# A change to a kernel

A Trainium2 kernel in raw Bass. Each change is traced through the code before it is run; then its result is given, and at the end why.

## The inputs

From the reference program:

~~~python
kernel_name = 'mk_recurrent_d1_jaxref_r2_9886c4'
_drawn_inputs = setup_inputs
def setup_inputs(seed: int=0):
    np.random.seed(seed)
    _w = jnp.asarray
    def _L0_attn_setup():
        import jax, jax.numpy as jnp
        import numpy as np
        D_MODEL = 512
        NUM_HEADS = 16
        HEAD_DIM = D_MODEL // NUM_HEADS
        THETA = 10000.0
        B, T = (4, 1024)
        def _cos_sin(seq_len, head_dim, theta):
            freqs = 1.0 / theta ** (jnp.arange(0, head_dim, 2, dtype=jnp.float32) / head_dim)
            t = jnp.arange(seq_len, dtype=jnp.float32)
            angles = jnp.outer(t, freqs)
            return jnp.concatenate([jnp.cos(angles), jnp.sin(angles)], axis=-1)
        def _apply_rope(x, cos_sin):
            x1 = x[..., 0::2]
            x2 = x[..., 1::2]
            half = x.shape[-1] // 2
            cos = cos_sin[:, :half]
            sin = cos_sin[:, half:]
            out = jnp.stack([x1 * cos - x2 * sin, x1 * sin + x2 * cos], axis=-1)
            return out.reshape(x.shape)
        key = jax.random.key(seed)
        k1, k2, k3 = jax.random.split(key, 3)
        x = jax.random.normal(k1, (B, T, D_MODEL), dtype=jnp.float32)
        W_qkv = jax.random.normal(k2, (3 * D_MODEL, D_MODEL), dtype=jnp.float32) * D_MODEL ** (-0.5)
        W_out = jax.random.normal(k3, (D_MODEL, D_MODEL), dtype=jnp.float32) * D_MODEL ** (-0.5)
        return {'x': x, 'W_qkv': W_qkv, 'W_out': W_out}
    _L0_attn_in = _L0_attn_setup()
    def _L0_ffn_setup():
        import jax, jax.numpy as jnp
        import numpy as np
        EMBED = 512
        NUM_EXPERTS = 8
        TOP_K = 2
        key = jax.random.key(seed)
        ks = jax.random.split(key, 6)
        scale = EMBED ** (-0.5)
        return {'x': jax.random.normal(ks[0], (4, 2048, EMBED), jnp.float32), 'router_w': jax.random.normal(ks[1], (EMBED, NUM_EXPERTS), jnp.float32) * scale, 'router_b': jnp.zeros((NUM_EXPERTS,), jnp.float32), 'we_gate': jax.random.normal(ks[2], (NUM_EXPERTS, EMBED, EMBED), jnp.float32) * scale, 'we_up': jax.random.normal(ks[3], (NUM_EXPERTS, EMBED, EMBED), jnp.float32) * scale, 'we_down': jax.random.normal(ks[4], (NUM_EXPERTS, EMBED, EMBED), jnp.float32) * scale}
    _L0_ffn_in = _L0_ffn_setup()
    _d = {'L0_attn_x': _L0_attn_in['x'], 'L0_attn_W_qkv': _L0_attn_in['W_qkv'], 'L0_attn_W_out': _L0_attn_in['W_out'], 'L0_ffn_router_w': _L0_ffn_in['router_w'], 'L0_ffn_router_b': _L0_ffn_in['router_b'], 'L0_ffn_we_gate': _L0_ffn_in['we_gate'], 'L0_ffn_we_up': _L0_ffn_in['we_up'], 'L0_ffn_we_down': _L0_ffn_in['we_down']}
    _x0 = _d['L0_attn_x']
    _d['L0_attn_x'] = jax.random.normal(jax.random.fold_in(jax.random.key(seed), 1), (4, 2048, 512), dtype=_x0.dtype)
    del _x0
    return _d
def setup_inputs(seed=0):
    import zlib
    import numpy as np
    out = dict(_drawn_inputs(seed))
    spreads = {'L0_ffn_router_b': (0.0, 0.643)}
    factors = {}
    for name, (base, spread) in spreads.items():
        noise = np.random.default_rng([zlib.crc32(name.encode()), seed]).standard_normal(out[name].shape)
        drawn = base * np.exp(spread * noise) if base else spread * noise
        out[name] = jnp.asarray(drawn.astype(out[name].dtype))
    for name, factor in factors.items():
        out[name] = (out[name] * factor).astype(out[name].dtype)
    return out
~~~

## The kernel

This version passes the check below. Parts that the changes do not touch are left out, as marked.

~~~python
import concourse.bass as bass
from concourse import mybir
from contextlib import ExitStack
B, T, D = 4, 2048, 512
H, DH = 16, 32
E = 8
P = 128
NTOK = B * T
KD = D // P
CH = 512
TPC = CH // P
NCH = NTOK // CH
CPB = T // CH
NT = NTOK // P
QUAD = P // DH
NG = H // QUAD
NIT = B * NG
BLK = 256
NBLK = 2 * NTOK // BLK + E
NSLOT = NBLK * BLK
# ... lines 21 to 23 left out
SCALE = 1.0 / float(DH) ** 0.5
EPS = 1e-5
UP = 1
PASSES = ((0, 0), (0, 1), (1, 0))
def build(nc, x, wqkvT, woutT, rwT, rb, wg, wu, wd, cos, sin, cmask, cmaskT, identb, ident, cst, out):
    f32, f32r, bf16 = mybir.dt.float32, mybir.dt.float32r, mybir.dt.bfloat16
# ... lines 30 to 33 left out
    qk_d = [dram("qT_parts", (B * H, 2, DH, T), f32), dram("kT_parts", (B * H, 2, DH, T), f32)]
    v_d = dram("v_rows", (NTOK, D), f32)
    xn_d = dram("xn_rows", (NTOK, D), f32)
    attn_d = dram("attnT", (NIT, P, T), f32)
    xs_d = dram("sorted_rows", (NSLOT, D), f32)
    ys_d = dram("expert_rows", (NSLOT, D), f32)
    top = ExitStack()
    def scope(ctx, stage, sems=None):
        def sb(name, shape, dt):
            return ctx.enter_context(nc.sbuf_tensor(f"{stage}_{name}", shape, dt))
        def ps(name):
            return ctx.enter_context(nc.psum_tensor(f"{stage}_{name}", [P, 512], f32))
        def sem(name):
            s = ctx.enter_context(nc.semaphore(f"{stage}_{name}"))
            if sems is not None:
                sems.append(s)
            return s
        return sb, ps, sem
    with top:
        sb, _, _ = scope(top, "kept")
        ident_sb = sb("ident_sb", [P, P], f32)
        logits = sb("logits", [P, NT, E], f32)
        pos = sb("pos", [P, 2, NT], i32)
        wts = sb("wts", [P, 2, NT], f32)
# ... lines 58 to 65 stand in the diff
    f32, f32r = mybir.dt.float32, mybir.dt.float32r
    ALU, ACT = mybir.AluOpType, mybir.ActivationFunctionType
    OC = 3 * D
    with ExitStack() as ctx:
        sems = []
        sb, ps, sem = scope(ctx, "project", sems)
# ... lines 72 to 74 left out
        cos_sb = sb("cos_sb", [P, T], f32)
        sin_sb = sb("sin_sb", [P, T], f32)
        with ExitStack() as c2:
            sb2, _, sem2 = scope(c2, "split")
# ... lines 79 to 82 left out
            block = c2.enter_context(nc.Block())
            @block.sync
            def _(sp):
                sp.dma_start(wraw[:, :, :], wqkvT.rearrange("(k p) o -> p k o", p=P)).then_inc(loaded, 16)
                sp.dma_start(rwraw[:, :, :], rwT.rearrange("(k p) e -> p k e", p=P)).then_inc(loaded, 16)
                sp.dma_start(rb_sb[:, :], rb).then_inc(loaded, 16)
                sp.dma_start(cos_sb[:, :], cos).then_inc(loaded, 16)
                sp.dma_start(sin_sb[:, :], sin).then_inc(loaded, 16)
                sp.dma_start(ident_sb[:, :], ident).then_inc(loaded, 16)
            @block.vector
            def _(dve):
                dve.wait_ge(loaded, 6 * 16)
                nc.vector.tensor_copy(rw[0][:, :, :], rwraw[:, :, :]).then_inc(high, 1)
                for k in range(KD):
                    nc.vector.tensor_copy(w[0][:, k, :], wraw[:, k, :]).then_inc(high, 1)
                dve.wait_ge(high, 1)
                nc.vector.tensor_tensor(rw[1][:, :, :], rwraw[:, :, :], rw[0][:, :, :].bitcast(f32),
                                        ALU.subtract).then_inc(low, 1)
                for k in range(KD):
                    dve.wait_ge(high, k + 2)
                    nc.vector.tensor_tensor(w[1][:, k, :], wraw[:, k, :], w[0][:, k, :].bitcast(f32),
                                            ALU.subtract).then_inc(low, 1)
                dve.wait_ge(low, KD + 1)
# ... lines 106 to 112 left out
        xT = [[sb(f"xT{n}_part{m}", [P, KD, CH], f32r) for m in range(2)] for n in range(2)]
        prod = sb("rope_products", [P, 2, 2, 2, CH], f32)
        rot = sb("rotated", [P, 2, CH], f32)
        rot_p = [sb(f"rotated_part{m}", [P, 2, 2, CH], f32r) for m in range(2)]
        v_sb = sb("v_sb", [P, TPC, D], f32)
        lt = sb("logitsT", [E, 2, CH], f32)
# ... lines 119 to 133 left out
        block = ctx.enter_context(nc.Block())
        NPAIR = 4
        def chunks(b):
            for j in range(CPB):
                yield b * CPB + j, j, b + (j + 1) // CPB, (j + 1) % CPB
        def rows(array, c):
            return array[bass.ds((c % NCH) * CH, CH), :].rearrange("(t p) d -> p t d", p=P)
        @block.sync
        def _(sp):
            for s in sems:
                sp.sem_inc(s, UP)
            for c in range(2):
                sp.dma_start(xin[c][:, :, :], rows(x, c)).then_inc(x_in[c], 16)
            with sp.Fori(0, B) as b:
                for c, j, _, _ in chunks(b):
                    sp.wait_ge(normed, (c + 1) * TPC + UP)
                    sp.sem_inc(moved_on, 1)
                    sp.dma_start(xin[j % 2][:, :, :], rows(x, c + 2)).then_inc(x_in[j % 2], 16)
                    for r in range(NPAIR):
                        q, m = c * NPAIR + r, r % 2
                        sp.wait_ge(r_hi, q * 2 + 2 + UP)
                        sp.sem_inc(moved_on, 1)
                        sp.wait_ge(r_lo[0], q + 1 + UP)
                        sp.sem_inc(moved_on, 1)
                        sp.wait_ge(r_lo[1], q + 1 + UP)
                        sp.sem_inc(moved_on, 1)
                        z, g = r // 2, r % 2
                        for part in range(2):
                            for h in range(2):
                                dst = qk_d[z][bass.ds(b * H + g * (H // 2), H // 2), part,
                                              h * (DH // 2):(h + 1) * (DH // 2), j * CH:(j + 1) * CH]
                                sp.dma_start(dst, rot_p[part][:, m, h, :].bitcast(f32)).then_inc(qk_out[m], 16)
            for n in range(2):
                sp.wait_ge(x_in[n], (NCH // 2 + 1) * 16 + UP)
                sp.wait_ge(qk_out[n], NCH * 2 * 64 + UP)
        @block.vector
        def _(dve):
            nc.vector.memset(eps[:, :], EPS).then_inc(eps_set, 1)
            def statistics(c, b, j):
# ... lines 173 to 177 left out
                dve.sem_inc(passed, 1)
# ... lines 179 to 229 left out
        def _(pool):
            with pool.Fori(0, B) as b:
                for c, j, _, _ in chunks(b):
                    for r in range(NPAIR):
                        q, m = c * NPAIR + r, r % 2
                        pool.wait_ge(r_hi, q * 2 + UP)
                        pool.wait_ge(r_lo[0], q + UP)
                        pool.wait_ge(r_lo[1], q + UP)
                        pool.wait_ge(prods, q * 4 + 3 + UP)
                        nc.gpsimd.tensor_tensor(rot[:, 0, :], prod[:, m, 0, 0, :], prod[:, m, 1, 0, :],
                                                ALU.subtract).then_inc(rots, 1)
                        pool.wait_ge(prods, q * 4 + 4 + UP)
                        nc.gpsimd.tensor_tensor(rot[:, 1, :], prod[:, m, 0, 1, :], prod[:, m, 1, 1, :],
                                                ALU.add).then_inc(rots, 1)
                        pool.wait_ge(r_hi, q * 2 + 1 + UP)
                        nc.gpsimd.tensor_tensor(rot_p[1][:, m, 0, :], rot[:, 0, :],
                                                rot_p[0][:, m, 0, :].bitcast(f32), ALU.subtract).then_inc(r_lo[0], 1)
        @block.scalar
        def _(act):
# ... lines 249 to 252 left out
            def store_rows(c, j):
                act.wait_ge(normed, (c + 1) * TPC + UP)
                act.dma_start(rows(xn_d, c), xn[j % 2][:, :, :]).then_inc(xn_out[j % 2], 16)
# ... lines 256 to 266 left out
            with act.Fori(0, B) as b:
                for c, j, b1, j1 in chunks(b):
# ... lines 269 to 275 left out
                    act.dma_start(rows(v_d, c), v_sb[:, :, :]).then_inc(v_out, 16)
# ... lines 277 to 293 left out
        @block.tensor
        def _(pe):
            def turn(c, j, k):
# ... lines 297 to 302 left out
                for t in range(TPC):
                    last = nc.tensor.transpose(tp[k % 2][:, t * P:(t + 1) * P],
                                               xn[j % 2][:, t, k * P:(k + 1) * P], ident_sb[:, :])
# ... lines 306 to 308 left out
            with pe.Fori(0, B) as b:
                for c, j, b1, j1 in chunks(b):
# ... lines 311 to 313 left out
                    for t in range(TPC):
                        pe.wait_ge(v_cp, c * TPC + max(0, t - 1) + UP)
                        for m, (k, (a, w2)) in enumerate([(k, p) for k in range(KD) for p in PASSES]):
# ... lines 317 to 320 left out
                    for m, (k, (a, w2)) in enumerate([(k, p) for k in range(KD) for p in PASSES]):
# ... lines 322 to 324 left out
                    for r in range(NPAIR):
                        for h in range(2):
                            pe.wait_ge(prods, (c * NPAIR + (r - 1 if r >= 2 else 0)) * 4 + UP)
                            col = (2 * r + h) * P
                            for m, (k, (a, w2)) in enumerate([(k, p) for k in range(KD) for p in PASSES]):
# ... lines 330 to 332 left out
                            if (r, h) == (0, 1):
                                pe.wait_ge(lt_cp, c + 1 + UP)
                                pe.sem_inc(passed, 1)
                                for u in range(TPC):
                                    last = nc.tensor.transpose(vp[0][:, u * E:(u + 1) * E],
                                                               lt[:, n, u * P:(u + 1) * P], ident_sb[0:E, 0:E])
# ... lines 339 to 343 left out
C_LESS = C_RUN + E * NT
C_ONE = C_LESS + P
C_THR = C_ONE + P
C_ROW = C_THR + RB
C_BLK = C_ROW + 2
C_SEL = C_BLK + NBLK
C_ALL = C_SEL + DH
def constants():
    import numpy as np
    c = np.zeros((P, C_ALL), np.float32)
    p = np.arange(P)
    c[:, C_IOTA:C_IOTA + E] = np.arange(E) - E
    run = np.ones((E, NT), np.float32)
    run[:, 0] = 0
    c[:, C_RUN:C_LESS] = run.reshape(-1)
    c[:, C_LESS:C_ONE] = p[:, None] < p[None, :]
    c[:, C_ONE:C_THR] = 1
    c[:, C_THR:C_ROW] = BLK * np.arange(RB)
    c[:, C_ROW:C_BLK] = p[:, None] + P * np.arange(2)
# ... lines 363 to 369 stand in the diff
        sb, ps, sem = scope(ctx, "route")
        cs = sb("consts", [P, C_ALL], f32)
        t3 = sb("tmp3", [P, NT, E], f32)
        m3 = sb("masked_logits", [P, NT, E], f32)
        hot = [sb(f"onehot{n}", [P, NT, E], f32) for n in range(2)]
        best = sb("best", [P, 2, NT], f32)
        idx = sb("first_index", [P, NT], f32)
        ex = sb("exp_difference", [P, NT], f32)
        both = sb("chosen", [P, E, NT], f32)
        upto = sb("chosen_up_to", [P, E, NT], f32)
        row = sb("row_of_choice", [P, E, NT], f32)
# ... lines 381 to 393 left out
        posf = sb("row_float", [P, 2, NT], f32)
        bc = sb("block_compare", [1, NBLK, E], f32)
        be = sb("block_expert", [1, NBLK], f32)
        cnt = ps("count_psum")
        got, step, counted, expd = sem("constants_in"), sem("dve_step"), sem("counted"), sem("exp_done")
        moved_on = sem("moved_on")
        block = ctx.enter_context(nc.Block())
        less, ones = cs[:, C_LESS:C_ONE], cs[:, C_ONE:C_THR]
        def per_expert(ap, n):
            return ap.rearrange("p (e o) -> p e o", o=1).to_broadcast([P, E, n])
# ... lines 404 to 409 stand in the diff
            done = [0]
            def link(ins):
                done[0] += 1
                ins.then_inc(step, 1)
                dve.wait_ge(step, done[0])
            v = nc.vector
            iota = cs[:, C_IOTA:C_RUN].rearrange("p (o e) -> p o e", o=1).to_broadcast([P, NT, E])
            dve.wait_ge(got, 16)
            for n, src in enumerate((logits, m3)):
                link(v.tensor_reduce(best[:, n, :], src[:, :, :], AX, ALU.max))
                top = best[:, n, :].rearrange("p (t o) -> p t o", o=1).to_broadcast([P, NT, E])
                link(v.tensor_tensor(t3[:, :, :], src[:, :, :], top, ALU.is_equal))
# ... lines 422 to 425 left out
                first = idx[:, :].rearrange("p (t o) -> p t o", o=1).to_broadcast([P, NT, E])
                link(v.tensor_tensor(hot[n][:, :, :], iota, first, ALU.is_equal))
                if n == 0:
                    link(v.scalar_tensor_tensor(out=m3[:, :, :], in0=hot[0][:, :, :], scalar=-3.0e38,
                                                in1=logits[:, :, :], op0=ALU.mult, op1=ALU.add))
# ... lines 431 to 433 left out
            link(v.tensor_scalar(wts[:, 1, :], ex[:, :], 1.0, None, ALU.add))
            link(v.reciprocal(wts[:, 0, :], wts[:, 1, :]))
            link(v.tensor_tensor(wts[:, 1, :], ex[:, :], wts[:, 0, :], ALU.mult))
# ... lines 437 to 440 left out
            link(v.tensor_copy(total[:, :], upto[:, :, NT - 1]))
# ... lines 442 to 447 left out
            link(v.tensor_tensor_scan(nbe[:, :], ones[:, 0:E], nb[:, :], 0.0, ALU.mult, ALU.add))
# ... lines 449 to 452 left out
            link(v.tensor_tensor(row[:, :, :], row[:, :, :], per_expert(rest[:, :], NT), ALU.add))
# ... lines 454 to 457 left out
            link(v.tensor_copy(pos[:, :, :], posf[:, :, :]))
# ... lines 459 to 461 left out
            link(v.tensor_tensor_scan(rest_to[:, :], ones[:, 0:E], rest[:, :], 0.0, ALU.mult, ALU.add))
# ... lines 463 to 474 left out
            link(v.tensor_copy(padpos[:, :], inside[:, :, :].rearrange("p e h -> p (e h)")))
            blk = cs[0:1, C_BLK:C_SEL].rearrange("p (i o) -> p i o", o=1).to_broadcast([1, NBLK, E])
# ... lines 477 to 480 left out
            link(v.tensor_copy(blk_e[:, :], be[:, :]))
        @block.scalar
        def _(act):
            act.wait_ge(step, marks["diff"])
            nc.scalar.activation(ex[:, :], ex[:, :], ACT.Exp).then_inc(expd, 1)
        @block.tensor
        def _(pe):
            pe.wait_ge(step, marks["total"])
            nc.tensor.matmul(cnt[:, 0:E], less, total[:, :], start=True, stop=True)
            nc.tensor.matmul(cnt[:, E:2 * E], ones, total[:, :], start=True, stop=True).then_inc(counted, 1)
def attention_plan():
    units = [(c, h) for c in range(CPB) for h in range(QUAD)]
# ... lines 493 to 501 left out
    for n, (c, h) in enumerate(units):
# ... lines 503 to 505 left out
        for kb in range(nkb):
            plan.append(("T", n, kb))
# ... lines 508 to 532 left out
    release(clock)
    plan += rest[:len(rest) // 2]
    release(clock + V_LAG)
    plan += rest[len(rest) // 2:]
    release(clock + 100)
# ... lines 538 to 551 stand in the diff
        ring = {"S": "s", "M": "t", "T": "t", "F": "t"}.get(step[0])
        for key in (step[0], ring):
            if key:
                at[key, step] = count.get(key, 0)
                count[key] = at[key, step] + 1
    NS, NTS, NV, NA, NZ, NU = count["s"], count["t"], count["T"], count["A"], count["Z"], len(units)
    def sums_of(n):
        return 2 * units[n][0] + TPC
    def steps(it, part):
        for kind, n, k in part:
            yield it + n // NU, (kind, n % NU, k)
    with ExitStack() as ctx:
# ... lines 564 to 572 stand in the diff
        of = sb("o_sum", [P, CH], f32)
        zf = sb("z_sum", [P, CPB, CH], f32)
        ot = sb("attn_out", [P, CPB, CH], f32)
        mx = sb("piece_max", [P, 2, TPC, CPB], f32)
# ... lines 577 to 586 stand in the diff
        zero = sb("zero_rows", [P, D], f32)
# ... lines 588 to 595 stand in the diff
        m4_done, m_hi, m_rest, m_mid, m_done = (sem("row_max_done"), sem("neg_max_high"), sem("neg_max_rest"),
                                                sem("neg_max_middle"), sem("neg_max_low"))
        o_cp, z_cp, inverted = sem("o_copied"), sem("z_copied"), sem("sums_inverted")
        ot_done, ot_out = sem("attn_out_done"), sem("attn_stored")
        idx_in, zeroed = sem("index_in"), sem("zeroed")
        x_in, sc_out, pads_out = sem0("xn_tile_in"), sem0("scattered"), sem0("pads_out")
        moved_on, passed = sem("moved_on"), sem("passed")
        block = ctx.enter_context(nc.Block())
        def after(it, per, step, key):
            return it * per + at[key, step] + 1 + UP
        def ring_free(it, per, index, size):
            return it * per + max(0, index - size + 1) + UP
        @block.sync
        def _(sp):
# ... lines 610 to 635 stand in the diff
                    nxt = (it + 1) % NIT
                    for c in range(CPB):
                        last = ("T", units.index((c, QUAD - 1)), TPC * (c + 1) - 1)
                        sp.wait_ge(t_full, after(it, NTS, last, "t"))
                        sp.sem_inc(moved_on, 1)
# ... lines 641 to 648 stand in the diff
                                     ot[:, c, :]).then_inc(ot_out, 16)
            sp.wait_ge(ot_out, NIT * CPB * 16 + UP)
            for n in range(2):
                sp.wait_ge(kv_in[n], (NIT // 2 + (n == 0)) * 64 + UP)
                sp.wait_ge(q_in[n], (NIT * 2 + 1) * 48 + UP)
        def sum_of_pair(index):
            _, n, k = next(s for s in plan if s[0] == "A" and at["A", s] == index)
            return "Z", n, k
        @block.gpsimd
        def _(pool):
            nc.gpsimd.memset(zero[:, :], 0.0).then_inc(zeroed, 1)
            pool.wait_ge(zeroed, 1 + UP)
            with pool.Fori(0, NIT) as it:
                for step in plan:
                    kind, n, k = step
                    if kind == "A":
                        a, b = at["T", ("T", n, 2 * k)], at["T", ("T", n, 2 * k + 1)]
                        mine = at["A", step]
                        pool.wait_ge(t_used, after(it, NTS, ("T", n, 2 * k + 1), "t"))
# ... lines 668 to 674 left out
                    elif kind == "O":
                        pool.wait_ge(t_used, after(it, NTS, ("F", n, 0), "t"))
                        pool.wait_ge(inverted, (it * CPB + n + 1) * 4 + UP)
                        pool.wait_ge(ot_out, it * CPB * 16 + UP)
                        nc.gpsimd.tensor_tensor(ot[:, n, :], of[:, :], zf[:, n, :], ALU.mult).then_inc(ot_done, 1)
                    elif kind == "X":
                        tile, phase = it * FT + n // 4, n % 4
                        if phase == 0:
                            pool.dma_start(xrow[:, :], xn_d[bass.ds(tile * P, P), :]).then_inc(x_in, 16)
                            nc.gpsimd.tensor_copy(place[:, :],
                                                  pos[:, :, bass.ds(tile, 1)].rearrange("p c o -> p (c o)"))\
                                .then_inc(idx_in, 1)
                            if n == 0:
                                nc.gpsimd.tensor_copy(pad_place[:, :], padpos[:, bass.ds(it, 1)]).then_inc(idx_in, 1)
                        elif phase == 1:
                            pool.wait_ge(idx_in, it * (FT + 1) + n // 4 + 2 + UP)
                            pool.wait_ge(x_in, (tile + 1) * 16)
                            pool.sem_inc(passed, 1)
                            for m in range(2):
                                nc.gpsimd.indirect_dma_start(
                                    xs_d[:, :], bass.IndirectOffsetOnAxis(ap=place[:, m:m + 1], axis=0),
                                    xrow[:, :], None, bounds_check=NSLOT - 1).then_inc(sc_out, 16)
                            if n == 1:
                                nc.gpsimd.indirect_dma_start(
                                    xs_d[:, :], bass.IndirectOffsetOnAxis(ap=pad_place[:, 0:1], axis=0),
                                    zero[:, :], None, bounds_check=NSLOT - 1).then_inc(pads_out, 16)
                        elif phase == 3:
                            pool.wait_ge(sc_out, (tile + 1) * 32)
                            pool.sem_inc(passed, 1)
                            if n == 3:
                                pool.wait_ge(pads_out, (it + 1) * 16)
# ... lines 706 to 717 stand in the diff
                    if kind == "S":
                        c = units[n][0]
                        t, piece = k
                        w = CH if piece < c else (t + 1) * P
# ... lines 722 to 733 left out
                        elif part is plan:
                            dve.wait_ge(t_full, after(it - 1, NTS, ("M", n - 2 + NU, 0), "t"))
                        dve.wait_ge(m4_done, done)
                        nc.vector.tensor_scalar(parts[:, :, KQ], m4[:, n % 2, :], -1.0, None, ALU.mult)\
                            .then_inc(m_hi, 1)
                        dve.wait_ge(m_hi, done)
                        nc.vector.scalar_tensor_tensor(out=rest[:, n % 2, :], in0=m4[:, n % 2, :], scalar=-1.0,
                                                       in1=parts[:, :, KQ], op0=ALU.mult, op1=ALU.subtract)\
                            .then_inc(m_rest, 1)
                        dve.wait_ge(m_rest, done)
                        nc.vector.tensor_copy(parts[:, :, KQ + 1], rest[:, n % 2, :]).then_inc(m_mid, 1)
                        dve.wait_ge(m_mid, done)
                        nc.vector.tensor_tensor(parts[:, :, KQ + 2], rest[:, n % 2, :], parts[:, :, KQ + 1],
                                                ALU.subtract).then_inc(m_done, 1)
                    elif kind == "R":
                        dve.wait_ge(z_cp, it * NU + (n + 1) * QUAD + UP)
                        cols = slice(k * P, (k + 1) * P)
                        nc.vector.reciprocal(zf[:, n, cols], zf[:, n, cols]).then_inc(inverted, 1)
            run(0, first)
            with dve.Fori(0, NIT) as i:
                run(i, plan)
        @block.scalar
        def _(act):
            def run(base, part):
                for it, step in steps(base, part):
                    kind, n, k = step
                    c = units[n][0]
                    if kind == "T":
                        nv = at["T", step]
                        off = max(0, k - TPC * c) * P
                        before = next((s for s in plan if s[0] == "T" and at["T", s] == nv - PR), None)
                        if before is None:
                            act.wait_ge(z_done, it * NZ + UP)
                        else:
                            _, bn, bk = before
# ... lines 769 to 775 left out
                        nc.scalar.activation(pt[:, nv % PR, 0:CH - off], tp_[at["t", step] % TR][:, 0:CH - off],
                                             ACT.Exp, scale=SCALE).then_inc(t_used, 1)
                    elif kind == "M":
                        c, h = units[n]
                        act.wait_ge(t_full, after(it, NTS, step, "t"))
                        nc.scalar.activation(qt[c % 2][KQ:KM, h, :], tp_[at["t", step] % TR][KQ:KM, :], ACT.Copy)\
                            .then_inc(t_used, 1)
                    elif kind == "F":
                        act.wait_ge(ot_done, (it + 1) * CPB + n + UP)
# ... lines 785 to 795 left out
                    elif kind == "C":
                        h = units[n][1]
                        if h == 0:
                            act.wait_ge(ot_done, it * CPB + c + 1 + UP)
                        act.wait_ge(z_done, after(it, NZ, ("Z", n, sums_of(n) - 1), "Z"))
                        for t in range(TPC):
                            cols = slice(t * P, (t + 1) * P)
                            last = nc.scalar.activation(zf[h * DH:(h + 1) * DH, c, cols],
                                                        z_ps[t * DH:(t + 1) * DH, cols], ACT.Copy)
                        last.then_inc(z_cp, 1)
            run(0, first)
            with act.Fori(0, NIT) as i:
# ... lines 808 to 815 stand in the diff
                    it, mine = 2 * turns + half + ahead, (half + ahead) % 2
                    kk, vv = kt[mine], vt[mine]
                    step = (kind, n, k)
                    c, h = units[n]
                    if kind == "S":
                        t, piece = k
                        if (t, piece, n) == (0, 0, 0):
                            pe.wait_ge(kv_in[mine], (turns + (half + ahead) // 2 + 1) * 64 + UP)
                        if (t, piece, h) == (0, 0, 0):
                            pe.wait_ge(q_in[c % 2], (it * 2 + c // 2 + 1) * 48 + UP)
                        w = CH if piece < c else (t + 1) * P
                        pe.wait_ge(s_used, ring_free(it, NS, at["s", step], SR))
                        dst = sp_[at["s", step] % SR]
                        if piece == c:
                            nc.tensor.matmul(dst[:, w - P:w], idb[:, :], mask[:, :], start=True, stop=False,
                                             skip_group_check=True)
                        nc.tensor.matmul(dst[:, 0:w], qt[c % 2][0:KQ, h, t * P:(t + 1) * P],
                                         kk[0:KQ, h, piece * CH:piece * CH + w], start=piece < c, stop=True,
                                         skip_group_check=True).then_inc(s_full, 1)
                    elif kind == "M":
                        pe.wait_ge(m_done, it * NU + n + 1 + UP)
                        pe.wait_ge(t_used, ring_free(it, NTS, at["t", step], TR))
                        for t in range(TPC):
                            last = nc.tensor.matmul(tp_[at["t", step] % TR][:, t * P:(t + 1) * P],
                                                    mneg[n % 2][:, t, :], idb[:, :], start=True, stop=True)
                        last.then_inc(t_full, 1)
                    elif kind == "T":
# ... lines 843 to 846 left out
                        dst = tp_[at["t", step] % TR]
                        diag = k >= TPC * c
                        if diag:
                            nc.tensor.matmul(dst[:, 0:P], idb[:, :], maskT[:, :], start=True, stop=False,
                                             skip_group_check=True)
                        nc.tensor.matmul(dst[:, 0:CH - off], kk[0:KM, h, k * P:(k + 1) * P],
                                         qt[c % 2][0:KM, h, off:CH], start=not diag, stop=True,
                                         skip_group_check=True).then_inc(t_full, 1)
                    elif kind == "V":
                        pe.wait_ge(t_used, after(it, NTS, ("T", n, k), "t"))
                        off = max(0, k - TPC * c) * P
                        g = k % QUAD
                        dst = o_ps
                        if k == 0:
                            pe.wait_ge(o_cp, it * NU + n + UP)
                            if c == 0:
                                nc.tensor.matmul(dst[:, :], zb[:, 0:P], zb[:, :], start=True, stop=False,
                                                 skip_group_check=True)
                        nc.tensor.matmul(dst[g * DH:(g + 1) * DH, off:CH], vv[:, k, h * DH:(h + 1) * DH],
                                         pt[:, at["T", ("T", n, k)] % PR, 0:CH - off], start=c > 0 and k < QUAD,
                                         stop=k >= TPC * (c + 1) - QUAD, skip_group_check=True)\
                            .then_inc(v_done, 1)
                    elif kind == "Z":
                        dst = z_ps
                        npair = 2 * c
                        if k < npair:
                            pe.wait_ge(paired, after(it, NA, ("A", n, k), "A"))
                            off, src = 0, pair[:, at["A", ("A", n, k)] % AR, :]
                        else:
                            kb = k - npair + TPC * c
                            off = (k - npair) * P
                            src = pt[:, at["T", ("T", n, kb)] % PR, :]
                        if k == 0:
                            pe.wait_ge(z_cp, it * NU + n + UP)
                        for t in range(off // P, TPC):
                            g, cols = slice(t * DH, (t + 1) * DH), slice(t * P, (t + 1) * P)
                            last = nc.tensor.matmul(dst[g, cols], ones[:, :], src[:, t * P - off:(t + 1) * P - off],
# ... lines 884 to 886 left out
                    elif kind == "F":
                        pe.wait_ge(o_cp, it * NU + (n + 1) * QUAD + UP)
# ... lines 889 to 897 left out
def experts(nc, scope, wg, wu, wd, xs_d, ys_d, ident_sb, blk_e):
# ... lines 899 to 903 left out
    with ExitStack() as ctx:
        sems = []
        sb, ps, sem = scope(ctx, "experts", sems)
# ... lines 907 to 924 left out
        block = ctx.enter_context(nc.Block())
        weights = [w.rearrange("e (k p) f -> p e k f", p=P) for w in (wg, wu, wd)]
        @block.sync
        def _(sp):
            for s in sems:
                sp.sem_inc(s, UP)
# ... lines 931 to 940 left out
            with sp.Fori(0, NBLK // 2) as i:
                for n in range(2):
                    b = 2 * i + n
                    nxt = (b + 1) % NBLK
                    sp.wait_ge(tr, b * 2 + UP)
                    sp.sem_inc(moved_on, 1)
                    load_rows(nxt, 1 - n)
                    for m in range(3):
                        sp.wait_ge(w_lo, b * PARTS + (m + 1) * KD + UP)
                        sp.sem_inc(moved_on, 1)
# ... lines 951 to 974 left out
        def _(pool):
            with pool.Fori(0, NBLK // 2) as i:
                for n in range(2):
                    b = 2 * i + n
                    for k in range(KD):
                        pool.wait_ge(h_hi, b * KD + k + 1 + UP)
                        nc.gpsimd.tensor_tensor(hp[n][1][:, k, :], hid[:, k, :], hp[n][0][:, k, :].bitcast(f32),
                                                ALU.subtract).then_inc(h_lo, 1)
        @block.vector
        def _(dve):
            for q in range(PARTS):
                low_part(dve, 0, 0, q)
            rows_low(dve, 0, 0)
            with dve.Fori(0, NBLK // 2) as i:
                for n in range(2):
                    b = 2 * i + n
                    dve.wait_ge(h_lo, b * KD + UP)
                    for f in range(KD):
                        dve.wait_ge(g_act, b * KD + f + 1 + UP)
                        nc.vector.tensor_tensor(hid[:, f, :], ups[f % 2][:, 0:BLK], gate[f % 2][:, :], ALU.mult)\
                            .then_inc(h_mul, 1)
                        if f < KD - 1:
                            for q in range(f * PPF, (f + 1) * PPF):
                                low_part(dve, b + 1, 1 - n, q)
                        if f == KD - 2:
                            rows_low(dve, b + 1, 1 - n)
                    for q in range(PARTS - PPF, PARTS):
                        low_part(dve, b + 1, 1 - n, q)
        @block.scalar
        def _(act):
# ... lines 1005 to 1035 left out
        def _(pe):
# ... lines 1037 to 1074 left out
def combine(nc, scope, x, woutT, attn_d, ys_d, pos, wts, out):
    f32, i32 = mybir.dt.float32, mybir.dt.int32
    ALU, ACT = mybir.AluOpType, mybir.ActivationFunctionType
    with ExitStack() as ctx:
        sems = []
        sb, ps, sem = scope(ctx, "combine", sems)
        sem0 = scope(ctx, "combine_pool")[2]
# ... lines 1082 to 1094 left out
        idx, got = sem("index_copied"), [sem0(f"gathered{n}") for n in range(2)]
# ... lines 1096 to 1100 left out
        block = ctx.enter_context(nc.Block())
# ... lines 1102 to 1106 left out
        def _(sp):
            for s in sems:
                sp.sem_inc(s, UP)
            sp.dma_start(wo[:, :, :], woutT.rearrange("(k p) o -> p k o", p=P)).then_inc(w_in, 16)
            with sp.Fori(0, NCH // 2) as i:
                for n in range(2):
                    c = 2 * i + n
                    sp.wait_ge(s_full[n], free(i))
                    sp.wait_ge(add[n], free(i))
                    sp.sem_inc(moved_on, 1)
                    batch, at_t = c // CPB, (c % CPB) * CH
                    sp.dma_start(at[n][:, :, :], attn_d[bass.ds(batch * NG, NG), :, bass.ds(at_t, CH)]
                                 .rearrange("g p t -> p g t")).then_inc(in_[n], 16)
                    sp.dma_start(xr[n][:, :, :], x[bass.ds(c * CH, CH), :].rearrange("(t p) d -> p t d", p=P))\
                      .then_inc(in_[n], 16)
        @block.gpsimd
        def _(pool):
            with pool.Fori(0, NCH // 2) as i:
                for n in range(2):
                    c = 2 * i + n
                    pool.wait_ge(mix[n], free(i))
                    nc.gpsimd.tensor_copy(ix[n][:, :, :], pos[:, :, bass.ds(c * TPC, TPC)]).then_inc(idx, 1)
                    pool.wait_ge(idx, c + 1 + UP)
                    pool.sem_inc(passed, 1)
                    for t in range(TPC):
                        for m, y in ((0, y1), (1, y2)):
                            nc.gpsimd.indirect_dma_start(y[n][:, t, :], None, ys_d[:, :],
                                                         bass.IndirectOffsetOnAxis(ap=ix[n][:, m, t:t + 1], axis=0),
                                                         bounds_check=NSLOT - 1).then_inc(got[n], 16)
        @block.vector
        def _(dve):
            with dve.Fori(0, NCH // 2) as i:
                for n in range(2):
                    c = 2 * i + n
                    nc.vector.tensor_copy(wt[n][:, :, :], wts[:, :, bass.ds(c * TPC, TPC)]).then_inc(wt_cp, 1)
                    dve.wait_ge(wt_cp, c + 1 + UP)
                    dve.wait_ge(got[n], (i + 1) * 2 * TPC * 16)
                    for t in range(TPC):
                        nc.vector.tensor_scalar(y1[n][:, t, :], y1[n][:, t, :], wt[n][:, 0, t:t + 1], None,
                                                ALU.mult).then_inc(y_w, 1)
                    for t in range(TPC):
                        dve.wait_ge(y_w, c * TPC + t + 1 + UP)
                        nc.vector.scalar_tensor_tensor(out=gate[n][:, t, :], in0=y2[n][:, t, :],
                                                       scalar=wt[n][:, 1, t:t + 1], in1=y1[n][:, t, :],
                                                       op0=ALU.mult, op1=ALU.add).then_inc(mix[n], 1)
                    dve.wait_ge(in_[n], (i + 1) * 32 + UP)
                    dve.wait_ge(o_out[n], i * 16 + UP)
                    for t in range(TPC):
                        dve.wait_ge(act_d[n], tiles(i, t))
                        dve.wait_ge(s_full[n], tiles(i, t))
                        nc.vector.tensor_tensor(res[n][:, t, :], sps[n][t][:, :], gate[n][:, t, :], ALU.mult)\
                            .then_inc(s_mul[n], 1)
                    for t in range(TPC):
                        dve.wait_ge(s_mul[n], tiles(i, t))
                        nc.vector.tensor_tensor(res[n][:, t, :], res[n][:, t, :], xr[n][:, t, :], ALU.add)\
                            .then_inc(add[n], 1)
        @block.scalar
        def _(act):
            with act.Fori(0, NCH // 2) as i:
                for n in range(2):
                    c = 2 * i + n
                    for t in range(TPC):
                        act.wait_ge(mix[n], tiles(i, t))
                        nc.scalar.activation(gate[n][:, t, :], gate[n][:, t, :], ACT.Silu).then_inc(act_d[n], 1)
                    act.wait_ge(add[n], tiles(i))
                    act.dma_start(out[bass.ds(c * CH, CH), :].rearrange("(t p) d -> p t d", p=P), res[n][:, :, :])\
                       .then_inc(o_out[n], 16)
            for n in range(2):
                act.wait_ge(o_out[n], NCH // 2 * 16 + UP)
        @block.tensor
        def _(pe):
            pe.wait_ge(w_in, 16 + UP)
            with pe.Fori(0, NCH // 2) as i:
                for n in range(2):
                    c = 2 * i + n
                    pe.wait_ge(in_[n], (i + 1) * 32 + UP)
                    pe.wait_ge(s_mul[n], free(i))
                    for t in range(TPC):
                        for k in range(NG):
                            last = nc.tensor.matmul(sps[n][t][:, :], at[n][:, k, t * P:(t + 1) * P], wo[:, k, :],
                                                    start=k == 0, stop=k == NG - 1)
                        last.then_inc(s_full[n], 1)
# ... lines 1189 to 1231 left out
~~~

## The check

Each version is built for the chip and then run in the instruction-level simulator with its race detector on. The run must end, and the outputs must be finite and agree with the reference within bounds. A version can fail by a data race, a semaphore race, a deadlock, NaN or inf, wrong values, a read of memory that it has not written, or a refusal by the build. The simulator fills memory that was never written with NaN and refuses most reads of bytes that still belong to an earlier tile. The race detector takes semaphore waits and drains, with what follows from them, as order. Queue order serves between TensorE's matmuls and transposes, except in the row-tile case below; on another engine it does not order a compute instruction's write after an earlier compute instruction's read, whatever the distance. It also counts as data races, when nothing orders them, two engines on one PSUM bank and 32-partition quadrant, reads included; two matmuls from different row tiles of one tiling mode into one bank and quadrant; and two Pool instructions in which different Q7 cores both read or both write the same 16 partitions, the cores being counted from each operand's start partition. A wait on an engine's compute instruction covers its earlier compute instructions. Most reads of SBUF or PSUM bytes last written under another tensor's name are refused, padding included.

## Change 1, to the kernel above

~~~diff
--- before.py
+++ after.py
@@ -58,8 +58,10 @@
         padpos = sb("padpos", [P, 2 * E], i32)
         blk_e = sb("blk_e", [1, NBLK], i32)
         project(nc, scope, x, wqkvT, rwT, rb, cos, sin, ident, ident_sb, logits, qk_d, v_d, xn_d)
-        route(nc, scope, cst, ident_sb, logits, pos, wts, padpos, blk_e)
-        attend(nc, scope, qk_d, v_d, xn_d, attn_d, xs_d, cmask, cmaskT, identb, cst, ident_sb, pos, padpos)
+        with ExitStack() as ctx:
+            operands = AttentionOperands(nc, scope, ctx, qk_d, v_d, cmask, cmaskT, identb, cst)
+            route(nc, scope, cst, logits, pos, wts, padpos, blk_e, operands)
+            attend(nc, scope, operands, xn_d, attn_d, xs_d, pos, padpos)
         experts(nc, scope, wg, wu, wd, xs_d, ys_d, ident_sb, blk_e)
         combine(nc, scope, x, woutT, attn_d, ys_d, pos, wts, out)
 def project(nc, scope, x, wqkvT, rwT, rb, cos, sin, ident, ident_sb, logits, qk_d, v_d, xn_d):
@@ -363,7 +365,7 @@
     c[:, C_BLK:C_SEL] = np.arange(NBLK)
     c[:, C_SEL:C_ALL] = (p[:, None] % DH) == np.arange(DH)
     return c
-def route(nc, scope, cst, ident_sb, logits, pos, wts, padpos, blk_e):
+def route(nc, scope, cst, logits, pos, wts, padpos, blk_e, attention):
     f32 = mybir.dt.float32
     ALU, ACT, AX = mybir.AluOpType, mybir.ActivationFunctionType, mybir.AxisListType.X
     with ExitStack() as ctx:
@@ -404,6 +406,10 @@
         @block.sync
         def _(sp):
             sp.dma_start(cs[:, :], cst).then_inc(got, 16)
+            attention.first_loads(sp)
+        @block.gpsimd
+        def _(pool):
+            attention.fill(pool)
         marks = {}
         @block.vector
         def _(dve):
@@ -538,14 +544,65 @@
     plan += [("R", CPB - 1, k) for k in range(4)] + [("F", CPB - 1, 0), ("M", NU, 0), ("O", CPB - 1, 0)]
     return units, scores(0) + scores(1) + [("M", 0, 0)], plan
 V_LAG, Z_LAG, C_LAG = 1, 3, 0
-def attend(nc, scope, qk_d, v_d, xn_d, attn_d, xs_d, cmask, cmaskT, identb, cst, ident_sb, pos, padpos):
+KQ = 3 * DH
+KM = KQ + 3
+class AttentionOperands:
+    def __init__(self, nc, scope, ctx, qk_d, v_d, cmask, cmaskT, identb, cst):
+        f32, f32r, bf16 = mybir.dt.float32, mybir.dt.float32r, mybir.dt.bfloat16
+        self.nc, self.qk_d = nc, qk_d
+        self.rows_v = v_d.rearrange("(k p) f -> p k f", p=P)
+        self.sems = []
+        sb, _, sem = scope(ctx, "attend_operands", self.sems)
+        self.kt = [sb(f"k_rows{n}", [P, QUAD, T], f32r) for n in range(2)]
+        self.qt = [sb(f"q_rows{n}", [P, QUAD, CH], f32r) for n in range(2)]
+        self.vt = [sb(f"v_blocks{n}", [P, NT // B, P], f32) for n in range(2)]
+        self.mask, self.maskT = sb("mask", [P, P], bf16), sb("maskT", [P, P], bf16)
+        self.idb = sb("identity_bf16", [P, P], bf16)
+        self.ones = sb("ones", [P, DH], f32)
+        self.zb = sb("zeros", [P, CH], bf16)
+        self.sel = sb("selector", [P, DH], f32)
+        self.constants = ((self.mask, cmask), (self.maskT, cmaskT), (self.idb, identb),
+                          (self.sel, cst[:, C_SEL:C_ALL]))
+        self.kv_in, self.q_in = [sem(f"kv_in{n}") for n in range(2)], [sem(f"q_in{n}") for n in range(2)]
+        self.cst_in, self.filled = sem("constants_in"), sem("filled")
+    def load_kv(self, sp, it, n):
+        f32, heads = mybir.dt.float32, bass.ds(it * QUAD, QUAD)
+        for rows, part in ((0, 0), (1, 1), (2, 0)):
+            sp.dma_start(self.kt[n][rows * DH:(rows + 1) * DH, :, :].bitcast(f32),
+                         self.qk_d[1][heads, part, :, :].rearrange("h d t -> d h t")).then_inc(self.kv_in[n], 16)
+        sp.dma_start(self.vt[n][:, :, :], self.rows_v[:, bass.ds((it // NG) * (T // P), T // P),
+                                                      bass.ds((it % NG) * P, P)]).then_inc(self.kv_in[n], 16)
+    def load_q(self, sp, it, c):
+        f32, heads = mybir.dt.float32, bass.ds(it * QUAD, QUAD)
+        for rows, part in ((0, 0), (1, 0), (2, 1)):
+            sp.dma_start(self.qt[c % 2][rows * DH:(rows + 1) * DH, :, :].bitcast(f32),
+                         self.qk_d[0][heads, part, :, c * CH:(c + 1) * CH].rearrange("h d t -> d h t"))\
+              .then_inc(self.q_in[c % 2], 16)
+    def first_loads(self, sp):
+        for s in self.sems:
+            sp.sem_inc(s, UP)
+        self.load_kv(sp, 0, 0)
+        self.load_q(sp, 0, 0)
+        self.load_q(sp, 0, 1)
+        for dst, src in self.constants:
+            sp.dma_start(dst[:, :], src).then_inc(self.cst_in, 16)
+    def fill(self, pool):
+        nc = self.nc
+        fills = [(self.ones[:, :], 1.0), (self.zb[:, :], 0.0)]
+        fills += [(self.kt[n][KQ:KM, :, :].bitcast(mybir.dt.float32), 1.0) for n in range(2)]
+        for n, (rows, value) in enumerate(fills):
+            nc.gpsimd.memset(rows, value).then_inc(self.filled, 1)
+            pool.wait_ge(self.filled, n + 1 + UP)
+def attend(nc, scope, operands, xn_d, attn_d, xs_d, pos, padpos):
     f32, f32r, bf16 = mybir.dt.float32, mybir.dt.float32r, mybir.dt.bfloat16
     i32 = mybir.dt.int32
     ALU, ACT, AX = mybir.AluOpType, mybir.ActivationFunctionType, mybir.AxisListType.X
     units, first, plan = attention_plan()
     SR, TR, PR, AR = 3, 3, 12, 4
-    KQ = 3 * DH
-    KM = KQ + 3
+    o = operands
+    kt, qt, vt, ones, zb = o.kt, o.qt, o.vt, o.ones, o.zb
+    mask, maskT, idb, sel = o.mask, o.maskT, o.idb, o.sel
+    kv_in, q_in, load_kv, load_q = o.kv_in, o.q_in, o.load_kv, o.load_q
     FT = NT // NIT
     at, count = {}, {}
     for step in first + [step for step in plan if step[1] < len(units)]:
@@ -564,9 +621,6 @@
         sems = []
         sb, ps, sem = scope(ctx, "attend", sems)
         sem0 = scope(ctx, "attend_pool")[2]
-        kt = [sb(f"k_rows{n}", [P, QUAD, T], f32r) for n in range(2)]
-        qt = [sb(f"q_rows{n}", [P, QUAD, CH], f32r) for n in range(2)]
-        vt = [sb(f"v_blocks{n}", [P, NT // B, P], f32) for n in range(2)]
         pt = sb("probsT", [P, PR, CH], f32)
         pair = sb("prob_pairs", [P, AR, CH], f32)
         o_ev = sb("o_partial", [P, QUAD, CH], f32)
@@ -577,10 +631,6 @@
         m4 = sb("row_max", [P, 2, TPC], f32)
         rest = sb("max_rest", [P, 2, TPC], f32)
         mneg = [sb(f"neg_max_parts{n}", [P, TPC, P], bf16) for n in range(2)]
-        mask, maskT, idb = sb("mask", [P, P], bf16), sb("maskT", [P, P], bf16), sb("identity_bf16", [P, P], bf16)
-        ones = sb("ones", [P, DH], f32)
-        zb = sb("zeros", [P, CH], bf16)
-        sel = sb("selector", [P, DH], f32)
         xrow = sb("xn_tile", [P, D], f32)
         place = sb("row_index", [P, 2], i32)
         pad_place = sb("pad_index", [P, 1], i32)
@@ -588,8 +638,7 @@
         sp_ = [ps(f"s_psum{n}") for n in range(SR)]
         tp_ = [ps(f"t_psum{n}") for n in range(TR)]
         o_ps, z_ps = ps("o_psum"), ps("z_psum")
-        cst_in, set_up = sem("constants_in"), sem("set_up")
-        kv_in, q_in = [sem(f"kv_in{n}") for n in range(2)], [sem(f"q_in{n}") for n in range(2)]
+        set_up = sem("set_up")
         s_full, s_used = sem("s_full"), sem("s_used")
         t_full, t_used = sem("t_full"), sem("t_used")
         v_done, z_done, paired = sem("v_done"), sem("z_done"), sem("paired")
@@ -610,26 +659,6 @@
             for s in sems:
                 sp.sem_inc(s, UP)
             sp.sem_inc(ot_done, CPB)
-            for dst, src in ((mask, cmask), (maskT, cmaskT), (idb, identb)):
-                sp.dma_start(dst[:, :], src).then_inc(cst_in, 16)
-            sp.dma_start(sel[:, :], cst[:, C_SEL:C_ALL]).then_inc(cst_in, 16)
-            def load_kv(it, n):
-                heads = bass.ds(it * QUAD, QUAD)
-                for rows, part in ((0, 0), (1, 1), (2, 0)):
-                    sp.dma_start(kt[n][rows * DH:(rows + 1) * DH, :, :].bitcast(f32),
-                                 qk_d[1][heads, part, :, :].rearrange("h d t -> d h t")).then_inc(kv_in[n], 16)
-                rows_v = v_d.rearrange("(k p) f -> p k f", p=P)
-                sp.dma_start(vt[n][:, :, :], rows_v[:, bass.ds((it // NG) * (T // P), T // P),
-                                                    bass.ds((it % NG) * P, P)]).then_inc(kv_in[n], 16)
-            def load_q(it, c):
-                heads = bass.ds(it * QUAD, QUAD)
-                for rows, part in ((0, 0), (1, 0), (2, 1)):
-                    sp.dma_start(qt[c % 2][rows * DH:(rows + 1) * DH, :, :].bitcast(f32),
-                                 qk_d[0][heads, part, :, c * CH:(c + 1) * CH].rearrange("h d t -> d h t"))\
-                      .then_inc(q_in[c % 2], 16)
-            load_kv(0, 0)
-            load_q(0, 0)
-            load_q(0, 1)
             with sp.Fori(0, NIT // 2) as i:
                 for n in range(2):
                     it = 2 * i + n
@@ -641,8 +670,8 @@
                         if c == 1:
                             sp.wait_ge(v_done, it * NV + UP)
                             sp.sem_inc(moved_on, 1)
-                            load_kv(nxt, 1 - n)
-                        load_q(it if c < 2 else nxt, (c + 2) % CPB)
+                            load_kv(sp, nxt, 1 - n)
+                        load_q(sp, it if c < 2 else nxt, (c + 2) % CPB)
                         sp.wait_ge(ot_done, (it + 1) * CPB + c + 1 + UP)
                         sp.sem_inc(moved_on, 1)
                         sp.dma_start(attn_d[bass.ds(it, 1), :, c * CH:(c + 1) * CH].rearrange("o p t -> (o p) t"),
@@ -706,12 +735,9 @@
                                 pool.sem_inc(passed, 1)
         @block.vector
         def _(dve):
-            nc.vector.memset(ones[:, :], 1.0).then_inc(set_up, 1)
-            nc.vector.memset(zb[:, :], 0.0).then_inc(set_up, 1)
             for n in range(2):
                 nc.vector.memset(mneg[n][:, :, :], 0.0).then_inc(set_up, 1)
-                nc.vector.memset(kt[n][KQ:KM, :, :].bitcast(f32), 1.0).then_inc(set_up, 1)
-            dve.wait_ge(set_up, 6 + UP)
+            dve.wait_ge(set_up, 2 + UP)
             def run(base, part):
                 for it, step in steps(base, part):
                     kind, n, k = step
@@ -808,8 +834,8 @@
                 run(i, plan)
         @block.tensor
         def _(pe):
-            pe.wait_ge(cst_in, 4 * 16 + UP)
-            pe.wait_ge(set_up, 6 + UP)
+            pe.wait_ge(o.cst_in, 4 * 16 + UP)
+            pe.wait_ge(set_up, 2 + UP)
             def run(turns, half, part):
                 for kind, n, k in part:
                     ahead, n = divmod(n, NU)
~~~

### Trace

1. The diff, hunk by hunk.
   - Build: an outer `ExitStack` holds an `AttentionOperands` object around `route` and `attend`.
   - Route signature: loses `ident_sb`, gains `attention`.
   - Route block: SP calls `attention.first_loads(sp)` after the `cs` load, and a new Pool body calls `attention.fill(pool)`.
   - New class: owns `kt`, `qt`, `vt`, masks, `idb`, `ones`, `zb`, `sel`, and the semaphores `kv_in`, `q_in`, `cst_in`, `filled`.
   - Attend: aliases those names; its allocations, `cst_in`, the two load helpers and the first loads go.
   - DVE body: four memsets go; the `set_up` wait falls from 6+UP to 2+UP. PE waits on `o.cst_in` and `set_up` 2+UP.

2. Names and scopes. The object enters its tensors on the outer stack, and `route` and `attend` each open an inner one, so the operands outlive both and close before `experts`. The stage prefix is `attend_operands`, so `attend_operands_constants_in` differs from `route_constants_in`. `KQ` and `KM` are now module values, 96 and 99. In `attend`, `load_kv` and `load_q` are bound methods, and both remaining calls pass `sp` first. The `o` alias must survive until the PE body; no printed line rebinds it. The dropped `ident_sb` parameters have no printed use in either function; some lines are left out.

3. Space while `route` runs. `kt` is 2 × 4 × 2048 × 4 = 64 KiB, `qt` 2 × 8 KiB, `vt` 2 × 8 KiB, the rest about 2 KiB, so near 98 KiB. The printed route tensors are mostly 2 KiB each, with `cs` near 4 KiB. The sum stays far below the roughly 208 KiB that the Trainium skill's SBUF page gives as usable. In `attend` the same buffers only move to another stack, with no growth.

4. Do the early DRAM reads meet writes still in flight? `load_kv(sp, 0, 0)` reads `qk_d[1]` and `v_d`, and `load_q` reads `qk_d[0]`, directly after `project`. Each pair r makes four stores of 16, and each parity m has two pairs per chunk, so one chunk adds 128 to `qk_out[m]`. After 16 chunks it stands at 2048+UP. SP's closing wait is `NCH * 2 * 64 + UP` = 2049, the full count. The final `v_out` wait lies in omitted lines. Could `route` have supplied the order for `v_d` before? Its printed SP body was only the `cs` load, and no printed route line waits on a project semaphore. The order therefore had to exist before `route` began, and it still holds.

5. Do the new tensors overwrite bytes that `project` still uses? The allocator may place the new tensors over `xT` or `xin`. SP waits for both `x_in` counts, and `qk_out` covers the stores from `rot_p`. The engines meet at the end of the project block. `cs` loads already reused project space under that same boundary. The operands and route tensors are live together, so they cannot overlap.

6. Semaphore values. SP in `first_loads` adds 1 to all six operand semaphores once. `attend` walks only its own `sems` list, so none gets a second UP. `kv_in[0]` then gets 4 × 16, reaching 65; PE at turn 0 waits for (0+0+1)·64+1 = 65. `q_in[0]` and `q_in[1]` reach 49, and PE waits for 49. `cst_in` gets four loads, reaching 65, against `4 * 16 + UP`.
   At a middle iteration, it = 6 (n = 0) loads `kv_in[1]` for iteration 7; the fourth such load brings it to 257, and PE at turn 3, half 0, with `ahead` 1, asks for (3+1)·64+1 = 257.
   At the end `kv_in[0]` has one first load plus eight, 577, and the SP drain wants (8+1)·64+1 = 577. `kv_in[1]` has eight, 513, and matches. Each `q_in` has 1 + 32 groups of 48, matching (16·2+1)·48+1.

7. Can `filled` be met by different increments? SP adds 1 at an unordered time, and Pool memsets add 1 each. After memset 0 Pool waits for 2, and at most 1+1 increments can exist, so both are required. The next waits are 3, 4 and 5, each equal to the whole total so far, because the next memset issues only after the wait. SP's increment waits on nothing from Pool, so there is no cycle.

8. Pool legality and core overlap. All four fills are in SBUF. The `kt` fills cover partitions 96 to 98 through a float32 view, as the DVE memsets did. `ones` and `zb` start at 0, so core 6 writes partitions 96 to 111; for `kt[...][KQ:KM]` the checker counts core 0 from partition 96. Two Pool writes of one 16-partition group by different cores would be the flagged case, and the Trainium skill's GPSIMD page warns that consecutive Pool instructions are no barrier between cores. The `pool.wait_ge(self.filled, n + 1 + UP)` after every memset closes it. The last wait, 5, precedes the block end, so the later `zero` memset in `attend` follows too.

9. Does PE see the fills? PE in `attend` has no wait on `filled`. Pool has observed completion of all four memsets before leaving the route block, and PE enters attend's block after the boundary. The same kind of order serves `ident_sb`: a DMA in the split block, a DVE wait on `loaded`, then PE transposes in the next block. `pos` follows that path from DVE to Pool. No fill completion is left open across the boundary.

10. The DMAs do cross the boundary unfinished. Their readers are PE matmuls on `kt`, `qt`, `vt`, `mask`, `maskT`, `idb` and `sel`, each behind `kv_in`, `q_in` or `cst_in` full counts. The first score reads `kk[0:KQ]` and `qt[...][0:KQ]`, all written by three 32-row loads. Rows 96 to 98 of `qt` are written by ACT at step "M" before a "T" reads `0:KM`; rows 96 to 98 of both `kt` buffers are filled. Later reloads write rows 0 to 95 only, so the ones persist. Rows 99 up are not in either printed operand.

11. `set_up`: SP's 1 plus two `mneg` memsets gives 3, equal to `2 + UP` on DVE and PE. The removed DVE wait covered `ones`, `zb` and `kt`, which step 9 replaces. DVE still orders its own `parts` writes after the `mneg` memsets.

12. Weighing: no fault is established. The riskiest access is PE's read of `kk[KQ:KM]` filled by Pool in another block, closed by `pool.wait_ge(self.filled, n + 1 + UP)` and the block boundary. What remains is omitted use of a dropped name and behaviour of DMAs in flight over a block end. The forecast is a pass.

Verdict before the run: it passes the check (chance of passing: 87 in 100).

### Result

The version failed with a semaphore race.

~~~text
SemaphoreRace: DVE (I-4061) increments semaphore 156:attend_neg_max_low from 2 to 3 and is not ordered after PE (I-6731)'s wait for it >= 2, which can be met by SP (I-3213) (incremented it to 1) and also by this update: on hardware the wait may pass after either.
~~~

## Trying a fix

The message names attend_neg_max_low, `m_done`. PE's wait for 2 is step M, n = 0: `it * NU + n + 1 + UP`. SP's 1 plus DVE's first increment meet it, but DVE's second, shown as 2 to 3, could stand in for SP's if SP were late. Formerly SP loaded K and Q after its `sem_inc` loop; PE's `kv_in` and `q_in` waits, then `s_full`, ordered DVE behind that loop. Moving those loads to `first_loads` removed the order. The `set_up` wait counts only SP's first increment in the loop, before `m_done`'s. DVE and PE need SP's last start increment, including `sp.sem_inc(ot_done, CPB)`, which lost the same cover. One `set_up` increment after it supplies this for every attend semaphore; Pool and ACT increments read by others follow through PE.

~~~diff
--- before.py
+++ after.py
@@ -660,4 +660,5 @@
                 sp.sem_inc(s, UP)
             sp.sem_inc(ot_done, CPB)
+            sp.sem_inc(set_up, 1)
             with sp.Fori(0, NIT // 2) as i:
                 for n in range(2):
@@ -738,5 +739,5 @@
             for n in range(2):
                 nc.vector.memset(mneg[n][:, :, :], 0.0).then_inc(set_up, 1)
-            dve.wait_ge(set_up, 2 + UP)
+            dve.wait_ge(set_up, 3 + UP)
             def run(base, part):
                 for it, step in steps(base, part):
@@ -836,5 +837,5 @@
         def _(pe):
             pe.wait_ge(o.cst_in, 4 * 16 + UP)
-            pe.wait_ge(set_up, 2 + UP)
+            pe.wait_ge(set_up, 3 + UP)
             def run(turns, half, part):
                 for kind, n, k in part:
~~~

`set_up` totals exactly 4: two from SP and two from the DVE memsets. Both waits ask for 4, so none can be replaced, and SP's last increment covers its whole starting loop and `ot_done`. SP waits for nothing before it, so no cycle arises. No space changes. The remaining risk is a second fault behind this one, in left-out lines or in the loads that cross the block boundary; it looks modest. Chance of passing: 86 in 100.

The patched version passed the check.

The run confirms that the patch removes the reported race and that no second fault was behind it in the simulator; the patched version was not run on a chip. The patch cures the fault for the check and keeps the early loads and fills. That Pool's and ACT's increments follow through PE rests in part on left-out lines. No run tested a hunk alone, but the waits have to rise together: one left at `2 + UP` could pass with a memset missing.

## Why change 1 failed

The rule is the check's: an increment that a wait does not count, and that could stand in for one it counts, must be ordered after that wait or after the increments it counted. `first` ends `scores(1) + [("M", 0, 0)]`, so DVE can go on without PE's wait. PE's opening `pe.wait_ge(cst_in, 4 * 16 + UP)` also protected these lines before.

By the code's arithmetic, a late start increment on a chip only delays the wait (not run).

On a chip. Only the checker objects to this; by the code and the pages no harm to the result on a chip follows (not run).

The trace in hindsight. Steps 6, 7 and 11 missed it. Step 6 checked that the totals of `kv_in`, `q_in` and `cst_in` agree, and step 7 asked about different increments only for `filled`. Step 11 counted `set_up` to 3 on DVE and PE and took this as enough. It is enough for `set_up` alone; the patched version makes that semaphore stand for the whole loop by a further increment.

Step 12 was wrong to forecast a pass and left this order off its list of what remained. No step asked what else the removed loads and their waits ordered. The removed line `sp.dma_start(dst[:, :], src).then_inc(cst_in, 16)` stood after SP's loop. Following its edge to PE into the new code, where `first_loads` runs in route's block, shows that it no longer covers attend's `sems`.

The printed counts in steps 3, 4 and 6 recount correctly.

To carry over. When loads move to an earlier block, check whether a wait on them also proved that the issuing engine had finished its start increments. For each wait on a semaphore still offset by `UP`, check that every increment which the wait does not count is ordered after the wait, or after the increments that it counts, the start increment included.
